# A change to a kernel

A Trainium2 kernel in raw Bass. Each change is traced through the code before it is run; then its result is given, and at the end why.

## The inputs

From the reference program:

~~~python
kernel_name = 'mk_adaln_ffn_d1_seqx_r2_032373'
_drawn_inputs = setup_inputs
def setup_inputs(seed: int=0):
    np.random.seed(seed)
    _w = jnp.asarray
    def _rec_inputs():
        import jax
        import jax.numpy as jnp
        _rk = jax.random.key(seed)
        x = -0.000125 + 0.9999 * jax.random.normal(jax.random.fold_in(_rk, 1), (2, 2048, 512), jnp.float32)
        _lenS = 2048 - jax.random.randint(jax.random.fold_in(_rk, 7), (2,), 0, max(1, 2048 // 4) + 1, jnp.int32)
        _lenS2 = 2048 - jax.random.randint(jax.random.fold_in(_rk, 8), (2,), 0, max(1, 2048 // 4) + 1, jnp.int32)
        cond_1024 = jax.random.uniform(jax.random.fold_in(_rk, 11), (2, 512), jnp.float32, 0.0, 0.999927)
        return (x, cond_1024)
    x, cond_1024 = _rec_inputs()
    def _L0_cond_setup():
        import jax, jax.numpy as jnp
        import numpy as np
        DT = 0.001
        key = jax.random.key(seed)
        k1, k2 = jax.random.split(key)
        inputs = jax.random.normal(k1, (16, 1024, 512), dtype=jnp.float32)
        initial_state = jax.random.uniform(k2, (16, 512), dtype=jnp.float32)
        return {'inputs': inputs, 'initial_state': initial_state}
    _L0_cond_all = _L0_cond_setup()
    _L0_cond_in = {k: v for k, v in _L0_cond_all.items() if k in ()}
    del _L0_cond_all
    def _L0_ffn_setup():
        import jax, jax.numpy as jnp
        import numpy as np
        B, S, D = (4, 1024, 512)
        N_EXPERTS, EXPERT_SIZE = (16, 128)
        WIDTH = N_EXPERTS * EXPERT_SIZE
        key = jax.random.key(seed)
        k_x, k_w1, k_w2, k_g = jax.random.split(key, 4)
        x = jax.random.normal(k_x, (B, S, D), dtype=jnp.float32)
        w1 = jax.random.normal(k_w1, (D, WIDTH), dtype=jnp.float32) / np.sqrt(D).astype(np.float32)
        b1 = jnp.zeros((WIDTH,), dtype=jnp.float32)
        w2 = jax.random.normal(k_w2, (WIDTH, D), dtype=jnp.float32) / np.sqrt(WIDTH).astype(np.float32)
        b2 = jnp.zeros((D,), dtype=jnp.float32)
        return {'x': x, 'w1': w1, 'b1': b1, 'w2': w2, 'b2': b2}
    _L0_ffn_all = _L0_ffn_setup()
    _L0_ffn_in = {k: v for k, v in _L0_ffn_all.items() if k in ('w1', 'b1', 'w2', 'b2')}
    del _L0_ffn_all
    return {'x': x, 'cond_1024': cond_1024, 'L0_ffn_w1': _L0_ffn_in['w1'], 'L0_ffn_b1': _L0_ffn_in['b1'], 'L0_ffn_w2': _L0_ffn_in['w2'], 'L0_ffn_b2': _L0_ffn_in['b2']}
def setup_inputs(seed=0):
    import zlib
    import numpy as np
    out = dict(_drawn_inputs(seed))
    spreads = {'L0_ffn_b1': (0.0, 0.8), 'L0_ffn_b2': (0.0, 0.8)}
    factors = {}
    for name, (base, spread) in spreads.items():
        noise = np.random.default_rng([zlib.crc32(name.encode()), seed]).standard_normal(out[name].shape)
        drawn = base * np.exp(spread * noise) if base else spread * noise
        out[name] = jnp.asarray(drawn.astype(out[name].dtype))
    for name, factor in factors.items():
        out[name] = (out[name] * factor).astype(out[name].dtype)
    return out
~~~

## The kernel

This version passes the check below. Parts that the changes do not touch are left out, as marked.

~~~python
from contextlib import ExitStack
import numpy as np
import concourse.bass as bass
from concourse import mybir
ALU = mybir.AluOpType
ACT = mybir.ActivationFunctionType
AXIS = mybir.AxisListType
F32 = mybir.dt.float32
BF16 = mybir.dt.bfloat16
I32 = mybir.dt.int32
P = 128
DT = 0.001
PER_DT = float(np.float32(1.0 / float(np.float32(DT))))
def spike_ffn(nc, x, x_turned, cond, cond_cols, w1, w1_turned, w2_rows, b1_cols, b2, out):
    B, S, D = x.shape
    F = w1.shape[1]
    BLK = S // P
    DC = D // P
    FC = F // P
    NE = B * DC
    ROWS = B * S
    XQ = 4
    TQ = BLK // XQ
    XH = 8
    TH = BLK // XH
    WQ = 4
    W1_GROUPS = ((0, 1), (1, 3), (3, 5), (5, 7), (7, 9), (9, 11), (11, 13), (13, 16))
    W2_GROUPS = ((0, 1), (1, 3), (3, 6), (6, 9), (9, 12), (12, 14), (14, 16))
    WARM = 8
    BY_HAND = 11
    FAR = 4.0 * ROWS
    NEVER = 1.0e30
    assert BLK == 16 and D == 512 and B == 2 and F == 2048
    x_blk = x.rearrange("b (p t) d -> b p t d", t=BLK)
    out_blk = out.rearrange("b (p t) d -> b p t d", t=BLK)
    out_rows = out.rearrange("b s d -> (b s) d")
    x_rows = x.rearrange("b s d -> (b s) d")
    x_sixteen = x_turned.rearrange("b d (k t) -> (b d k) t", t=BLK)
    def piece(q):
        return slice(q * TQ, (q + 1) * TQ)
    with ExitStack() as ctx:
        def sb(name, shape, dt=F32):
            return ctx.enter_context(nc.sbuf_tensor(name, shape, dt))
        def sem(name):
            return ctx.enter_context(nc.semaphore(name))
        def psum(name, banks=1):
            return ctx.enter_context(nc.psum_tensor(name, [P, banks * 512], F32))
        x_sb = [sb(f"x_sb{b}", [P, BLK, D]) for b in range(B)]
        table_hidden = sb("table_hidden", [P, FC, D])
        w2_sb = sb("w2_sb", [P, FC, D])
        w1_sb = sb("w1_sb", [P, DC, F])
        total_two = sb("total_two", [P, TH, D])
        total = [sb(f"total{b}", [P, D]) for b in range(B)]
        block_sum = sb("block_sum", [P, B, DC, P + 1])
        under = [sb(f"under{b}", [P, DC, P]) for b in range(B)]
        idle_part = sb("idle_part", [P, D])
        idle_row = sb("idle_row", [P, D])
        b2_row = sb("b2_row", [P, D])
        block_hot = [sb(f"block_hot{b}", [P, DC, P], BF16) for b in range(B)]
        block_hot_t = [sb(f"block_hot_t{b}", [P, DC, P], BF16) for b in range(B)]
        token_under = sb("token_under", [P, NE, BLK + 1], BF16)
        token_hot = sb("token_hot", [P, NE, BLK], BF16)
        many = [sb(f"many{b}", [P, BLK]) for b in range(B)]
        many_run = [sb(f"many_run{b}", [P, BLK], BF16) for b in range(B)]
        grid = [sb(f"grid{b}", [P, 2 * BLK], BF16) for b in range(B)]
        member_run = [sb(f"member_run{b}", [P, DC], BF16) for b in range(B)]
        place_hot = [sb(f"place_hot{b}", [P, DC, P], BF16) for b in range(B)]
        facts_high = sb("facts_high", [P, NE, 3], BF16)
        facts_low = sb("facts_low", [P, NE, 3], BF16)
        w1_at = [sb(f"w1_at{b}", [P, 1], I32) for b in range(B)]
        place_fact = [sb(f"place_fact{b}", [P, 2]) for b in range(B)]
        place_slot = [sb(f"place_slot{b}", [P, P]) for b in range(B)]
        spk_t = sb("spk_t", [P, DC, P])
        ident = sb("ident", [P, P])
        ident_b = sb("ident_b", [P, P], BF16)
        ones_b = sb("ones_b", [P, P], BF16)
        upper_b = sb("upper_b", [P, P], BF16)
        up_to = sb("up_to", [P, P])
        ones = sb("ones", [P, P])
        token_keep = sb("token_keep", [P, DC * BLK], BF16)
        b1_col = sb("b1_col", [P, FC])
        relu_b1 = sb("relu_b1", [P, FC])
        minus_relu_b1 = sb("minus_relu_b1", [P, FC])
        start_c = sb("start_c", [P, NE])
        goal = sb("goal", [P, 2, NE])
        half_ulp = sb("half_ulp", [P, 2, NE])
        start_t = sb("start_t", [P, 2, NE])
        below = sb("below", [P, 2, NE])
        theta_p = sb("theta_p", [P, 2, NE])
        theta_q = sb("theta_q", [P, 2, NE])
        theta_c = sb("theta_c", [P, 2, NE])
        theta = sb("theta", [P, 2, NE])
        theta_sum = sb("theta_sum", [P, 2, NE])
        part_i = sb("part_i", [P, 1], I32)
        name_i = sb("name_i", [P, P + 1], I32)
        name_f = sb("name_f", [P, P + 1])
        block_name = name_f[:, 0:P]
        slot_name = name_f[:, 1:P + 1]
        sixteen_i = sb("sixteen_i", [P, NE], I32)
        sixteen_f = sb("sixteen_f", [P, NE])
        blocks_under = sb("blocks_under", [P, NE])
        sum_at = sb("sum_at", [P, NE])
        sixteen_at = sb("sixteen_at", [P, NE], I32)
        rates = sb("rates", [P, NE, BLK])
        climb = sb("climb", [P, NE, BLK])
        slot_part = sb("slot_part", [P, DC, BLK])
        count_part = sb("count_part", [P, NE, BLK])
        met = sb("met", [P, NE])
        is_member = sb("is_member", [P, NE])
        place = sb("place", [P, NE])
        row_at = sb("row_at", [P, NE])
        not_single = sb("not_single", [P, NE])
        to_single = sb("to_single", [P, NE], I32)
        none_far = sb("none_far", [P, 1])
        from_general = sb("from_general", [P, 1], I32)
        general_x = sb("general_x", [P, D])
# ... lines 117 to 182 left out
        first_columns_ready = sem("first_columns_ready")
        table_hidden_ready = sem("table_hidden_ready")
        table_summed = sem("table_summed")
        table_rows_ready = sem("table_rows_ready")
        totals_ready = sem("totals_ready")
        totals_summed = sem("totals_summed")
        blocks_compared = sem("blocks_compared")
        sums_ready = sem("sums_ready")
        idle_part_cleared = sem("idle_part_cleared")
        b2_first_in = sem("b2_first_in")
        idle_part_ready = sem("idle_part_ready")
        idle_term_ready = sem("idle_term_ready")
        idle_hand_ready = sem("idle_hand_ready")
        sixteen_listed = sem("sixteen_listed")
        sixteen_got = [sem(f"sixteen_got{b}") for b in range(B)]
        token_ready = sem("token_ready")
        blocks_picked = sem("blocks_picked")
        blocks_turned = sem("blocks_turned")
        blocks_copied = sem("blocks_copied")
        tokens_counted = sem("tokens_counted")
        general_run = sem("general_run")
        general_before = sem("general_before")
        general_numbered = sem("general_numbered")
        given_back = sem("given_back")
        members_counted = sem("members_counted")
        members_before = sem("members_before")
        places_ready = sem("places_ready")
        places_summed = sem("places_summed")
        places_listed = sem("places_listed")
        slots_placed = sem("slots_placed")
        rows_summed = sem("rows_summed")
        singles_listed = sem("singles_listed")
        general_listed = sem("general_listed")
        general_got = sem("general_got")
        odd_ready = sem("odd_ready")
        checks_summed = sem("checks_summed")
        redo_ready = sem("redo_ready")
        idle_summed = sem("idle_summed")
        idle_copied = sem("idle_copied")
        idle_added = [[sem(f"idle_added{b}_{q}") for q in range(XQ)] for b in range(B)]
        idle_stored = [sem(f"idle_stored{b}") for b in range(B)]
        hidden_summed = sem("hidden_summed")
        hidden_ready = sem("hidden_ready")
        out_summed = sem("out_summed")
        row_ready = sem("row_ready")
        singles_scattered = sem("singles_scattered")
        general_scattered = sem("general_scattered")
        again_init_in = sem("again_init_in")
        again_turned = sem("again_turned")
        again_at_ready = sem("again_at_ready")
        again_got = sem("again_got")
        again_spk_ready = sem("again_spk_ready")
        again_spk_turned = sem("again_spk_turned")
        again_spk_copied = sem("again_spk_copied")
        again_hidden_summed = sem("again_hidden_summed")
        again_hidden_ready = sem("again_hidden_ready")
        again_out_summed = sem("again_out_summed")
        again_row_ready = sem("again_row_ready")
        again_scattered = sem("again_scattered")
        passed = sem("passed")
        loop_step = sem("loop_step")
        def over(ap, n):
            return ap.rearrange("p (t o) -> p t o", o=1).to_broadcast([P, ap.shape[1], n])
        def along(ap, m):
            return ap.rearrange("p (o k) -> p o k", o=1).to_broadcast([P, m, ap.shape[1]])
        def own(b):
            return slice(b * DC, (b + 1) * DC)
        w1_group = [g for g, (begin, end) in enumerate(W1_GROUPS) for _ in range(begin, end)]
        w2_group = [g for g, (begin, end) in enumerate(W2_GROUPS) for _ in range(begin, end)]
        def redo_count(eng):
            return eng.value_load(redo_i[0:1, 0:1], min_val=1, max_val=BLK + 1)
        block = ctx.enter_context(nc.Block())
        @block.sync
        def _(sp):
            def load_w1_turned(g):
                begin, end = W1_GROUPS[g]
                sp.dma_start(table_hidden[:, begin:end, :], w1_turned[:, begin:end, :]).then_inc(w1_turned_in[g], 16)
            def load_w2(g):
                begin, end = W2_GROUPS[g]
                sp.dma_start(w2_sb[:, begin:end, :], w2_rows[:, begin:end, :]).then_inc(w2_in[g], 16)
            def load_x(h):
                b, half = h // XH, h % XH
                tokens = slice(half * TH, (half + 1) * TH)
                sp.dma_start(x_sb[b][:, tokens, :], x_blk[b, :, tokens, :]).then_inc(x_in[b][half], 16)
            def store_idle(b, q):
                sp.wait_ge(idle_added[b][q], 1)
                sp.dma_start(out_blk[b, :, piece(q), :], x_sb[b][:, piece(q), :]).then_inc(idle_stored[b], 16)
            load_w1_turned(0)
            load_w2(0)
            load_w1_turned(1)
            load_w2(1)
            sp.dma_start(start_c[:, :], cond_cols).then_inc(start_in, 16)
            load_w2(2)
            load_w1_turned(2)
            for g in range(3, 7):
                load_w2(g)
            for g, begin, end in ((3, 0, 2), (4, 2, 7), (5, 7, 12)):
                for h in range(begin, end):
                    load_x(h)
                load_w1_turned(g)
            for h in range(12, 16):
                load_x(h)
            load_w1_turned(6)
            load_w1_turned(7)
            sp.dma_start(b2_row[:, :], b2.rearrange("(o d) -> o d", o=1).to_broadcast([P, D])).then_inc(b2_in, 16)
            for b in range(B):
                for q in range(XQ):
                    store_idle(b, q)
            for b in range(B):
                sp.wait_ge(idle_stored[b], 16 * XQ)
            sp.wait_ge(singles_scattered, 16 * NE)
            sp.wait_ge(general_scattered, 16)
        @block.gpsimd
        def _(pool):
            steps = [0]
            def chain(ins):
                steps[0] += 1
                ins.then_inc(pool_step, 1)
                pool.wait_ge(pool_step, steps[0])
            chain(pool.memset(ones[:, :], 1.0))
            pool.sem_inc(ones_ready, 1)
            chain(pool.memset(ident[:, :], 0.0))
            chain(pool.memset(ident_b[:, :], 0.0))
            chain(pool.memset(ones_b[:, :], 1.0))
            pool.iota(part_i[:, :], pattern=[[1, 1]], base=0, channel_multiplier=1).then_inc(const_ready, 1)
            pool.iota(name_i[:, :], pattern=[[1, P + 1]], base=0, channel_multiplier=0).then_inc(const_ready, 1)
            pool.iota(sixteen_i[:, :], pattern=[[P * P, NE]], base=0, channel_multiplier=P).then_inc(const_ready, 1)
            pool.affine_select(out=up_to[:, :], in_=ones[:, :], compare_op=ALU.is_ge, fill=0.0, base=0,
                               pattern=[[1, P]], channel_multiplier=-1).then_inc(const_ready, 1)
            pool.wait_ge(first_columns_ready, 1)
            pool.affine_select(out=ident[:, :], in_=ident[:, :], compare_op=ALU.not_equal, fill=1.0, base=0,
                               pattern=[[-1, P]], channel_multiplier=1).then_inc(const_ready, 1)
            pool.affine_select(out=ident_b[:, :], in_=ident_b[:, :], compare_op=ALU.not_equal, fill=1.0, base=0,
                               pattern=[[-1, P]], channel_multiplier=1).then_inc(const_ready, 1)
            pool.affine_select(out=upper_b[:, :], in_=ones_b[:, :], compare_op=ALU.is_gt, fill=0.0, base=0,
                               pattern=[[1, P]], channel_multiplier=-1).then_inc(const_ready, 1)
            def rise_levels():
                pool.wait_ge(goals_ready, 1)
                pool.wait_ge(start_in, 16)
                chain(pool.tensor_copy(start_t[:, :, :], along(start_c[:, :], 2)))
                chain(pool.tensor_tensor(below[:, :, :], start_t[:, :, :], goal[:, :, :], ALU.subtract))
                chain(pool.tensor_tensor(below[:, :, :], below[:, :, :], half_ulp[:, :, :], ALU.add))
                chain(pool.tensor_scalar(theta_p[:, :, :], below[:, :, :], -(1.0 - 2.0 ** -24), None, ALU.mult))
                chain(pool.tensor_scalar(theta_q[:, :, :], below[:, :, :], -1.0, None, ALU.mult))
                chain(pool.tensor_scalar(theta[:, :, :], theta_q[:, :, :], 2.0 ** -24 * (1 + 2.0 ** -10), None, ALU.mult))
                chain(pool.tensor_tensor(theta[:, :, :], theta[:, :, :], theta_q[:, :, :], ALU.add))
                for guess in (theta_q, theta_p):
                    chain(pool.tensor_tensor(theta_c[:, :, :], guess[:, :, :], start_t[:, :, :], ALU.add))
                    chain(pool.tensor_tensor(theta_c[:, :, :], theta_c[:, :, :], goal[:, :, :], ALU.subtract))
                    chain(pool.tensor_scalar(theta_c[:, :, :], theta_c[:, :, :], 0.0, None, ALU.is_ge))
                    chain(pool.tensor_tensor(guess[:, :, :], guess[:, :, :], theta_c[:, :, :], ALU.mult))
                    chain(pool.tensor_scalar(theta_c[:, :, :], theta_c[:, :, :], -1.0, 1.0, ALU.mult, ALU.add))
                    chain(pool.tensor_tensor(theta[:, :, :], theta[:, :, :], theta_c[:, :, :], ALU.mult))
                    chain(pool.tensor_tensor(theta[:, :, :], theta[:, :, :], guess[:, :, :], ALU.add))
                chain(pool.tensor_scalar(theta_sum[:, :, :], theta[:, :, :], PER_DT, None, ALU.mult))
                chain(pool.tensor_scalar(theta_c[:, 0, :], theta[:, 0, :], 0.0, NEVER, ALU.is_le, ALU.mult))
                chain(pool.tensor_tensor(theta_sum[:, 0, :], theta_sum[:, 0, :], theta_c[:, 0, :], ALU.add))
            def names():
                pool.wait_ge(const_ready, 3)
                chain(pool.tensor_copy(name_f[:, :], name_i[:, :]))
                chain(pool.tensor_copy(facts_low[:, :, 0:1].rearrange("p e o -> p (e o)"), part_i[:, :].to_broadcast([P, NE])))
                chain(pool.tensor_copy(sixteen_f[:, :], sixteen_i[:, :]))
            rise_levels()
            names()
            pool.sem_inc(levels_ready, 1)
            for k in range(1, FC - BY_HAND):
                pool.wait_ge(idle_term_ready, k + 1)
                chain(pool.tensor_tensor(idle_term[0], idle_term[0], idle_term[k], ALU.add))
            pool.wait_ge(idle_hand_ready, 1)
            pool.tensor_tensor(idle_part[:, :], idle_part[:, :], idle_term[0], ALU.add).then_inc(idle_part_ready, 1)
            last_row = pool.to_reg(ROWS - 1)
            def get_sixteens(b):
                pool.wait_ge(sixteen_listed, b + 1)
                for c in range(DC):
                    col = b * DC + c
                    pool.indirect_dma_start(out=rates[:, col, :], out_offset=None, in_=x_sixteen,
                                            in_offset=bass.IndirectOffsetOnAxis(ap=sixteen_at[:, col:col + 1], axis=0)
                                            ).then_inc(sixteen_got[b], 16)
            def get_w1(b):
                pool.wait_ge(places_listed, b + 1)
                pool.indirect_dma_start(out=w1_got_rows[b], out_offset=None, in_=w1,
                                        in_offset=bass.IndirectOffsetOnAxis(ap=w1_at[b][:, :], axis=0)
                                        ).then_inc(w1_got[b], 16)
            def add_row(to, row):
                pool.indirect_dma_start(out=out_rows, out_offset=bass.IndirectOffsetOnAxis(ap=to, axis=0),
                                        in_=row, in_offset=None, bounds_check=last_row, oob_is_err=False,
                                        compute_op=ALU.add).then_inc(singles_scattered, 16)
            def add_idle(b, begin, end):
                for t in range(begin, end):
                    pool.wait_ge(x_summed[b], t // TH + 1)
                    last = pool.tensor_tensor(x_sb[b][:, t, :], x_sb[b][:, t, :], idle_row[:, :], ALU.add)
                    if t % TQ == TQ - 1:
                        last.then_inc(idle_added[b][t // TQ], 1)
            pool.wait_ge(idle_copied, 1)
            add_idle(0, 0, 6)
            get_sixteens(0)
            add_idle(0, 6, 12)
            get_sixteens(1)
            get_w1(0)
            get_w1(1)
            pool.wait_ge(general_listed, 1)
            pool.indirect_dma_start(out=general_x[:, :], out_offset=None, in_=x_rows,
                                    in_offset=bass.IndirectOffsetOnAxis(ap=from_general[:, :], axis=0)
                                    ).then_inc(general_got, 16)
            add_idle(1, 12, 16)
            pool.wait_ge(singles_listed, 1)
            for b in range(B):
                pool.wait_ge(idle_stored[b], 16 * XQ)
                for c in range(DC):
                    col = b * DC + c
                    pool.wait_ge(table_rows_ready, c + 1)
                    add_row(to_single[:, col:col + 1], table_row[c])
            pool.wait_ge(redo_ready, 1)
            redo = redo_count(pool)
            pool.wait_ge(row_ready, 1)
            pool.indirect_dma_start(out=out_rows, out_offset=bass.IndirectOffsetOnAxis(ap=to_general[:, :], axis=0),
                                    in_=new_row, in_offset=None, bounds_check=last_row, oob_is_err=False
                                    ).then_inc(general_scattered, 16)
            with pool.If(redo > 1):
                pool.wait_ge(singles_scattered, 16 * NE)
                pool.wait_ge(general_scattered, 16)
                pool.dma_start(w1_sb[:, :, :], w1.rearrange("(c p) f -> p c f", p=P)).then_inc(w1_in, 16)
                pool.dma_start(own_init, cond.rearrange("(o b) d -> o b d", o=1).to_broadcast([P, B, D])).then_inc(
                    again_init_in, 16)
                for b in range(B):
                    with pool.Fori(1, redo) as tile:
                        pool.wait_ge(again_at_ready, tile + b * BLK)
                        pool.sem_inc(passed, 1)
                        pool.indirect_dma_start(out=own_x, out_offset=None, in_=x_rows,
                                                in_offset=bass.IndirectOffsetOnAxis(ap=own_at_i[:, :], axis=0)
                                                ).then_inc(again_got, 16)
                        pool.wait_ge(again_row_ready, tile + b * BLK)
                        pool.sem_inc(passed, 1)
                        pool.indirect_dma_start(out=out_rows,
                                                out_offset=bass.IndirectOffsetOnAxis(ap=own_at_i[:, :], axis=0),
                                                in_=own_row, in_offset=None, bounds_check=last_row,
                                                oob_is_err=False).then_inc(again_scattered, 16)
                        pool.wait_ge(again_scattered, tile * 16 + b * BLK * 16)
                        pool.sem_inc(passed, 1)
                    pool.sem_inc(passed, 1)
                pool.sem_inc(passed, 1)
        @block.scalar
        def _(act):
            steps = [0]
            def chain(ins):
                steps[0] += 1
                ins.then_inc(act_step, 1)
                act.wait_ge(act_step, steps[0])
            act.dma_start(b1_col[:, :], b1_cols).then_inc(b1_in, 16)
            def table_chunk(m, part):
                act.wait_ge(w1_turned_in[w1_group[m]], 16)
                weights = table_hidden[:, m, part]
                chain(act.activation(weights, weights, ACT.Relu, bias=b1_col[:, m:m + 1], scale=PER_DT))
                act.activation(weights, weights, ACT.Identity, bias=minus_relu_b1[:, m:m + 1]).then_inc(table_hidden_ready, 1)
            def idle_product(k):
                m = BY_HAND + k
                act.wait_ge(w2_in[w2_group[m]], 16)
                act.activation(idle_term[k], w2_sb[:, m, :], ACT.Copy, scale=relu_b1[:, m:m + 1]).then_inc(idle_term_ready, 1)
            def copy_blocks(b):
                act.wait_ge(blocks_turned, b + 1)
                act.activation(block_hot_t[b][:, :, :], ps_small[:, :].rearrange("p (c k) -> p c k", c=DC),
                               ACT.Copy).then_inc(blocks_copied, 1)
            def copy_sums(b):
                act.wait_ge(blocks_compared, b + 1)
                act.activation(block_sum[:, b, :, 1:P + 1], ps_turn[:, :].rearrange("p (c k) -> p c k", c=DC),
                               ACT.Copy).then_inc(sums_ready, 1)
            act.wait_ge(idle_part_cleared, 1)
            act.dma_start(idle_part[0:1, :], b2.rearrange("(o d) -> o d", o=1)).then_inc(b2_first_in, 16)
            act.wait_ge(b1_in, 16)
            act.activation(relu_b1[:, :], b1_col[:, :], ACT.Relu).then_inc(relu_b1_ready, 1)
            act.wait_ge(b1_ready, 1)
            for c in range(1, DC):
                table_chunk(0, slice(c * P, (c + 1) * P))
            for half in range(2):
                table_chunk(1, slice(half * 2 * P, (half + 1) * 2 * P))
            for m in range(2, FC):
                table_chunk(m, slice(0, D))
                if 2 <= m <= 4:
                    for k in range(max(0, 2 * m - 5), 2 * m - 3):
                        idle_product(k)
                if m == 6:
                    act.wait_ge(idle_summed, 1)
# ... lines 465 to 473 left out
            def relu_hidden(m, summed, count, ready):
                act.wait_ge(summed, count)
                act.activation(hidden[m], ps_hidden[m % 2][:, 0:P], ACT.Relu,
                               bias=b1_col[:, m:m + 1], scale=PER_DT).then_inc(ready, 1)
# ... lines 478 to 498 left out
        def _(dve):
            steps = [0]
            def chain(ins):
                steps[0] += 1
                ins.then_inc(dve_step, 1)
                dve.wait_ge(dve_step, steps[0])
# ... lines 505 to 519 left out
            def first_columns():
                dve.wait_ge(b1_in, 16)
                dve.tensor_scalar(minus_relu_b1[:, :], b1_col[:, :], -1.0, 0.0, ALU.mult, ALU.min).then_inc(b1_ready, 1)
                dve.wait_ge(w1_turned_in[0], 16)
                weights = table_hidden[:, 0, 0:P]
                chain(dve.tensor_scalar(weights, weights, PER_DT, b1_col[:, 0:1], ALU.mult, ALU.add))
                dve.wait_ge(b1_ready, 1)
                dve.tensor_scalar(weights, weights, 0.0, minus_relu_b1[:, 0:1], ALU.max, ALU.add).then_inc(
                    first_columns_ready, 1)
            def idle_by_hand(m):
                if m == 0:
                    dve.wait_ge(relu_b1_ready, 1)
                    dve.wait_ge(b2_first_in, 16)
                dve.wait_ge(w2_in[w2_group[m]], 16)
                step = dve.scalar_tensor_tensor(out=ps_idle[:, :] if m < BY_HAND - 1 else idle_part[:, :],
                                                in0=w2_sb[:, m, :], scalar=relu_b1[:, m:m + 1],
                                                in1=ps_idle[:, :] if m > 0 else idle_part[:, :], op0=ALU.mult, op1=ALU.add)
                if m < BY_HAND - 1:
                    chain(step)
                else:
                    step.then_inc(idle_hand_ready, 1)
            def block_totals(b, begin, end):
# ... lines 542 to 544 left out
                for h in range(begin, end):
                    dve.wait_ge(x_in[b][h], 16)
                    tokens = x_sb[b][:, h * TH:(h + 1) * TH, :]
                    if h == 0:
                        step = dve.tensor_scalar(sums, tokens, 0.0, None, ALU.max)
                    else:
                        step = dve.scalar_tensor_tensor(out=sums if h < XH - 1 else total_two[:, :, :], in0=tokens, scalar=0.0,
                                                        in1=sums, op0=ALU.max, op1=ALU.add)
                    step.then_inc(x_summed[b], 1)
# ... lines 554 to 557 left out
            def find_blocks(b):
                mine = own(b)
                dve.wait_ge(levels_ready, 1)
                dve.wait_ge(totals_summed, b + 1)
                chain(dve.tensor_tensor(under[b][:, :, :], ps_turn[:, :].rearrange("p (c k) -> p c k", c=DC),
                                        over(theta_sum[:, 0, mine], P), ALU.is_lt))
                dve.sem_inc(blocks_compared, 1)
                chain(dve.tensor_reduce(blocks_under[:, mine], under[b][:, :, :], AXIS.X, ALU.add))
                dve.scalar_tensor_tensor(out=sixteen_at[:, mine], in0=blocks_under[:, mine], scalar=float(P - 1),
                                         in1=sixteen_f[:, mine], op0=ALU.min, op1=ALU.add).then_inc(sixteen_listed, 1)
            def find_sums(b):
                mine = own(b)
                dve.wait_ge(sums_ready, b + 1)
                chain(dve.scalar_tensor_tensor(out=under[b][:, :, :], in0=under[b][:, :, :], scalar=DT,
                                               in1=block_sum[:, b, :, 1:P + 1], op0=ALU.mult, op1=ALU.mult))
                chain(dve.tensor_reduce(sum_at[:, mine], under[b][:, :, :], AXIS.X, ALU.max))
            def pick_blocks(b):
                dve.tensor_tensor(block_hot[b][:, :, :], over(blocks_under[:, own(b)], P), along(block_name, DC),
                                  ALU.is_equal).then_inc(blocks_picked, 1)
                chain(dve.tensor_scalar(facts_high[:, own(b), 2:3].rearrange("p e o -> p (e o)"), blocks_under[:, own(b)],
                                        float(BLK), float(b * S), ALU.mult, ALU.add))
# ... lines 579 to 591 left out
            def find_general(b):
                dve.wait_ge(tokens_counted, b + 1)
                chain(dve.tensor_scalar(many[b][:, :], ps_counts[b], 1.5, None, ALU.is_gt))
                chain(dve.tensor_tensor_scan(many_run[b][:, :], ones[:, 0:BLK], many[b][:, :], 0.0, ALU.mult, ALU.add))
                chain(dve.tensor_copy(grid[b][:, BLK:2 * BLK], ps_counts[b]))
                dve.sem_inc(general_run, 1)
            def number_general(b):
                dve.wait_ge(general_before, b + 1)
                chain(dve.scalar_tensor_tensor(out=grid[b][:, 0:BLK], in0=many_run[b][:, :], scalar=ps_before[b],
                                               in1=many[b][:, :], op0=ALU.add, op1=ALU.mult))
                dve.sem_inc(general_numbered, 1)
            def find_slots(b):
                mine = own(b)
                dve.wait_ge(given_back, b + 1)
                chain(dve.tensor_tensor(slot_part[:, :, :], ps_back[:, mine, 0:BLK], token_hot[:, mine, :], ALU.mult))
                with nc.allow_low_precision(reason="whole numbers that the type holds"):
                    chain(dve.tensor_reduce(facts_high[:, mine, 1:2].rearrange("p e o -> p (e o)"), slot_part[:, :, :],
                                            AXIS.X, ALU.add))
            def count_members(b):
                mine = own(b)
                chain(dve.tensor_scalar(is_member[:, mine], facts_high[:, mine, 1:2].rearrange("p e o -> p (e o)"), 0.5, None,
                                        ALU.is_gt))
                chain(dve.tensor_tensor_scan(member_run[b][:, :], ones[:, 0:DC], is_member[:, mine], 0.0, ALU.mult, ALU.add))
                dve.sem_inc(members_counted, 1)
                with nc.allow_low_precision(reason="whole numbers that the type holds"):
                    chain(dve.tensor_reduce(facts_low[:, mine, 2:3].rearrange("p e o -> p (e o)"),
                                            token_under[:, mine, 1:BLK], AXIS.X, ALU.add))
            def place_members(b):
                mine = own(b)
                dve.wait_ge(members_before, b + 1)
                chain(dve.scalar_tensor_tensor(out=place[:, mine], in0=member_run[b][:, :], scalar=ps_members[b],
                                               in1=is_member[:, mine], op0=ALU.add, op1=ALU.mult))
                chain(dve.tensor_tensor(place_hot[b][:, :, :], over(place[:, mine], P), along(slot_name, DC), ALU.is_equal))
                dve.sem_inc(places_ready, 1)
            def list_places(b):
                dve.wait_ge(places_summed, b + 1)
                dve.tensor_copy(w1_at[b][:, :], ps_places[b][:, 0:1]).then_inc(places_listed, 1)
                dve.tensor_copy(place_fact[b][:, 1:2], ps_places[b][:, 2:3])
                dve.tensor_scalar(place_slot[b][:, :], slot_name, ps_places[b][:, 1:2], None, ALU.is_equal).then_inc(
                    slots_placed, 1)
            def list_singles():
                chain(dve.tensor_tensor(count_part[:, :, :], ps_back[:, :, BLK:2 * BLK], token_hot[:, :, :], ALU.mult))
                chain(dve.tensor_reduce(met[:, :], count_part[:, :, :], AXIS.X, ALU.add))
                chain(dve.tensor_tensor(row_at[:, :], facts_high[:, :, 2:3].rearrange("p e o -> p (e o)"),
                                        facts_low[:, :, 2:3].rearrange("p e o -> p (e o)"), ALU.add))
                chain(dve.tensor_scalar(not_single[:, :], met[:, :], 1.0, FAR, ALU.not_equal, ALU.mult))
                dve.tensor_tensor(to_single[:, :], row_at[:, :], not_single[:, :], ALU.add).then_inc(singles_listed, 1)
            def find_odd():
                dve.tensor_tensor(over_two[:, :].rearrange("p (b c) -> p b c", b=B), block_sum[:, :, :, P],
                                  theta_sum[:, 1, :].rearrange("p (b c) -> p b c", b=B), ALU.is_ge)
                chain(dve.tensor_scalar(under_zero[:, :], start_c[:, :], 0.0, float(2 * P), ALU.is_lt, ALU.mult))
                chain(dve.scalar_tensor_tensor(out=over_two[:, :], in0=over_two[:, :], scalar=float(2 * P), in1=under_zero[:, :],
                                               op0=ALU.mult, op1=ALU.add))
                chain(dve.tensor_reduce(checks[:, 3:4], over_two[:, :], AXIS.X, ALU.add))
            def count_crowd():
                chain(dve.tensor_tensor(checks[:, 0:1], many_run[0][:, BLK - 1:BLK], many_run[1][:, BLK - 1:BLK], ALU.add))
                for b in range(B):
                    chain(dve.tensor_copy(checks[:, b + 1:b + 2], member_run[b][:, DC - 1:DC]))
                dve.sem_inc(odd_ready, 1)
            def list_general():
                dve.wait_ge(rows_summed, 1)
                chain(dve.tensor_scalar(slot_count[:, :], ps_rows[:, 0:1], 1.0, None, ALU.max))
                chain(dve.reciprocal(slot_count[:, :], slot_count[:, :]))
                chain(dve.tensor_scalar(slot_row[:, :], ps_rows[:, 1:2], slot_count[:, 0:1], None, ALU.mult))
                chain(dve.tensor_scalar(none_far[:, :], ps_rows[:, 0:1], 0.5, FAR, ALU.is_lt, ALU.mult))
                dve.tensor_copy(from_general[:, :], slot_row[:, :])
                dve.tensor_tensor(to_general[:, :], slot_row[:, :], none_far[:, :], ALU.add).then_inc(general_listed, 1)
            def judge():
                dve.wait_ge(checks_summed, 1)
                chain(dve.tensor_scalar(crowd[:, :], ps_checks[:, 0:4], P + 0.5, float(BLK), ALU.is_gt, ALU.mult))
                chain(dve.tensor_reduce(redo_f[:, :], crowd[:, :], AXIS.X, ALU.max))
                dve.tensor_scalar(redo_i[:, :], redo_f[:, :], 1.0, None, ALU.add).then_inc(redo_ready, 1)
            def add_idle(b, begin, end):
                dve.wait_ge(idle_copied, 1)
                tokens = x_sb[b][:, begin:end, :]
                last = dve.tensor_tensor(tokens, tokens, along(ps_idle[:, :], end - begin), ALU.add)
                if end % TQ == 0:
                    last.then_inc(idle_added[b][end // TQ - 1], 1)
            first_columns()
            for m in range(BY_HAND):
                idle_by_hand(m)
            block_totals(0, 0, XH)
            block_totals(1, 0, 2)
            find_blocks(0)
            block_totals(1, 2, 6)
            find_sums(0)
            block_totals(1, 6, XH)
            pick_blocks(0)
            find_blocks(1)
            find_tokens(0)
            pick_blocks(1)
            find_general(0)
            find_sums(1)
            number_general(0)
            find_slots(0)
            count_members(0)
            place_members(0)
            find_tokens(1)
            list_places(0)
            find_general(1)
            number_general(1)
            find_odd()
            find_slots(1)
            count_members(1)
            place_members(1)
            list_places(1)
            add_idle(0, 12, 16)
            list_singles()
            count_crowd()
            list_general()
            add_idle(1, 0, 4)
            add_idle(1, 4, 8)
            add_idle(1, 8, 12)
            judge()
            dve.wait_ge(general_got, 16)
            dve.wait_ge(b2_in, 16)
            chain(dve.tensor_tensor(general_x[:, :], general_x[:, :], b2_row[:, :], ALU.add))
            dve.wait_ge(out_summed, 1)
            dve.tensor_tensor(new_row, ps_out[:, :], general_x[:, :], ALU.add).then_inc(row_ready, 1)
            def loop_chain(ins):
                ins.then_inc(loop_step, 1)
                dve.wait_ge(loop_step, 1)
                dve.sem_clear(loop_step)
            def round_down(to, sums):
                loop_chain(dve.tensor_copy(own_near, sums))
                loop_chain(dve.tensor_tensor(to, own_near, sums, ALU.is_gt))
                loop_chain(dve.tensor_tensor(to, own_near, to, ALU.subtract))
            def again_spikes(b, tile):
                dve.sem_inc(again_at_ready, 1)
                dve.wait_ge(again_got, tile * 16 + b * BLK * 16)
                loop_chain(dve.tensor_scalar(own_rate, own_x, 0.0, DT, ALU.max, ALU.mult))
                loop_chain(dve.tensor_tensor(own_run, own_run, own_rate, ALU.add))
                loop_chain(dve.tensor_tensor(own_rate, own_run, own_before, ALU.add))
                loop_chain(dve.tensor_tensor(own_rate, own_rate, own_init[:, b, :], ALU.add))
                round_down(own_floor, own_rate)
                loop_chain(dve.tensor_tensor(own_floor, own_floor, end_floor, ALU.min))
                loop_chain(dve.tensor_tensor(own_rate, end_floor, own_floor, ALU.subtract))
                loop_chain(dve.scalar_tensor_tensor(out=own_floor, in0=own_rate, scalar=is_last[:, 0:1], in1=own_floor,
                                                    op0=ALU.mult, op1=ALU.add))
                loop_chain(dve.tensor_tensor(own_spk, own_floor, old_floor, ALU.subtract))
                dve.sem_inc(again_spk_ready, 1)
                loop_chain(dve.tensor_copy(old_floor, own_floor))
                loop_chain(dve.tensor_scalar(own_token[:, :], own_token[:, :], 1.0, None, ALU.add))
                loop_chain(dve.tensor_scalar(is_last[:, :], own_token[:, :], BLK - 1.0, None, ALU.is_equal))
                dve.wait_ge(again_out_summed, tile + b * BLK)
                loop_chain(dve.tensor_tensor(own_row, ps_out[:, :], b2_row[:, :], ALU.add))
                loop_chain(dve.tensor_tensor(own_row, own_row, own_x, ALU.add))
                dve.sem_inc(again_row_ready, 1)
                dve.wait_ge(again_scattered, tile * 16 + b * BLK * 16)
                loop_chain(dve.tensor_scalar(own_at[:, :], own_at[:, :], 1.0, None, ALU.add))
                loop_chain(dve.tensor_copy(own_at_i[:, :], own_at[:, :]))
            dve.wait_ge(redo_ready, 1)
            redo = redo_count(dve)
            for b in range(B):
                dve.wait_ge(idle_stored[b], 16 * XQ)
            with dve.If(redo > 1):
                dve.wait_ge(again_init_in, 16)
                for b in range(B):
                    dve.wait_ge(again_turned, b + 1)
                    loop_chain(dve.tensor_scalar(own_before, ps_turn[:, :], DT, None, ALU.mult))
                    loop_chain(dve.tensor_scalar(own_after, ps_met[:, :], DT, None, ALU.mult))
                    loop_chain(dve.tensor_tensor(own_rate, own_before, own_init[:, b, :], ALU.add))
                    round_down(old_floor, own_rate)
                    loop_chain(dve.tensor_tensor(own_rate, own_after, own_init[:, b, :], ALU.add))
                    round_down(end_floor, own_rate)
                    loop_chain(dve.memset(own_run, 0.0))
                    loop_chain(dve.memset(own_token[:, :], 0.0))
                    loop_chain(dve.memset(is_last[:, :], 0.0))
                    loop_chain(dve.tensor_scalar(own_at[:, :], part_i[:, :], float(BLK), float(b * S), ALU.mult, ALU.add))
                    loop_chain(dve.tensor_copy(own_at_i[:, :], own_at[:, :]))
                    with dve.Fori(1, redo) as tile:
                        again_spikes(b, tile)
                    dve.sem_inc(passed, 1)
                dve.sem_inc(passed, 1)
            dve.sem_inc(passed, 1)
        @block.tensor
        def _(pe):
            def parts_ready(m, end):
                if m == 0:
                    return end - 1
                return DC - 1 + (end + 1) // 2 if m == 1 else DC + m
            def table_part(m, begin, end):
                if m == 0 and end == 1:
                    pe.wait_ge(first_columns_ready, 1)
                else:
                    pe.wait_ge(table_hidden_ready, parts_ready(m, end))
                pe.wait_ge(w2_in[w2_group[m]], 16)
                for c in range(begin, end):
                    last = pe.matmul(ps_table[c][:, :], table_hidden[:, m, c * P:(c + 1) * P], w2_sb[:, m, :],
                                     start=(m == 0), stop=(m == FC - 1))
                if end == DC:
                    last.then_inc(table_summed, 1)
            def table_chunk(m):
                table_part(m, 0, DC)
            def sum_idle():
                pe.wait_ge(idle_part_ready, 1)
                pe.matmul(ps_idle[:, :], ones[:, :], idle_part[:, :], start=True, stop=True).then_inc(idle_summed, 1)
            def sum_totals(b):
                pe.wait_ge(totals_ready, b + 1)
                if b > 0:
                    pe.wait_ge(sums_ready, b)
                else:
                    pe.wait_ge(const_ready, 4)
                for c in range(DC):
                    last = pe.matmul(ps_turn[:, c * P:(c + 1) * P], total[b][:, c * P:(c + 1) * P], up_to[:, :],
                                     start=True, stop=True)
                last.then_inc(totals_summed, 1)
            def turn_blocks(b):
                pe.wait_ge(blocks_picked, b + 1)
                if b == 0:
                    pe.wait_ge(const_ready, 6)
                else:
                    pe.wait_ge(blocks_copied, b)
                for c in range(DC):
                    last = pe.matmul(ps_small[:, c * P:(c + 1) * P], block_hot[b][:, c, :], ident_b[:, :], start=True, stop=True)
                last.then_inc(blocks_turned, 1)
            def count_tokens(b):
                pe.wait_ge(token_ready, b + 1)
                for c in range(DC):
                    last = pe.matmul(ps_counts[b], block_hot[b][:, c, :], token_hot[:, b * DC + c, :],
                                     start=(c == 0), stop=(c == DC - 1))
                last.then_inc(tokens_counted, 1)
            def count_before(b):
                pe.wait_ge(general_run, b + 1)
                pe.wait_ge(const_ready, 7)
                last = pe.matmul(ps_before[b], upper_b[:, :], many_run[b][:, BLK - 1:BLK], start=True, stop=(b == 0))
                if b > 0:
                    last = pe.matmul(ps_before[b], ones_b[:, :], many_run[0][:, BLK - 1:BLK], start=False, stop=True)
                last.then_inc(general_before, 1)
            def give_back(b):
                pe.wait_ge(general_numbered, b + 1)
                pe.wait_ge(blocks_copied, b + 1)
                for c in range(DC):
                    last = pe.matmul(ps_back[:, b * DC + c, :], block_hot_t[b][:, c, :], grid[b][:, :], start=True, stop=True)
                last.then_inc(given_back, 1)
            def count_members(b):
                pe.wait_ge(members_counted, b + 1)
                pe.wait_ge(sums_ready, B)
                pe.matmul(ps_members[b], upper_b[:, :], member_run[b][:, DC - 1:DC], start=True, stop=True).then_inc(
                    members_before, 1)
            def sum_places(b):
                pe.wait_ge(places_ready, b + 1)
                for facts in (facts_high, facts_low):
                    for c in range(DC):
                        last = pe.matmul(ps_places[b], place_hot[b][:, c, :], facts[:, b * DC + c, :],
                                         start=(facts is facts_high and c == 0), stop=(facts is facts_low and c == DC - 1))
                last.then_inc(places_summed, 1)
            def sum_rows():
                pe.wait_ge(slots_placed, B)
                for b in range(B):
                    last = pe.matmul(ps_rows, place_slot[b][:, :], place_fact[b][:, :], start=(b == 0), stop=(b == B - 1))
                last.then_inc(rows_summed, 1)
            def general_first(m):
                if m >= 2:
                    pe.wait_ge(hidden_ready, m - 1)
                for b in range(B):
                    last = pe.matmul(ps_hidden[m % 2][:, 0:P], w1_got_rows[b][:, m * P:(m + 1) * P], place_slot[b][:, :],
                                     start=(b == 0), stop=(b == B - 1))
                last.then_inc(hidden_summed, 1)
            def general_second(m):
                if m == 0:
                    pe.wait_ge(table_rows_ready, 1)
                pe.wait_ge(hidden_ready, m + 1)
                last = pe.matmul(ps_out[:, :], hidden[m], w2_sb[:, m, :], start=(m == 0), stop=(m == FC - 1))
                if m == FC - 1:
                    last.then_inc(out_summed, 1)
            def sum_checks():
                pe.wait_ge(odd_ready, 1)
                pe.wait_ge(table_rows_ready, DC)
                pe.matmul(ps_checks[:, 0:4], ones[:, :], checks[:, :], start=True, stop=True).then_inc(checks_summed, 1)
            def first_layer(ready, base):
                for m in range(FC):
                    if m >= 2:
                        pe.wait_ge(ready, base + m - 1)
                    for c in range(DC):
                        last = pe.matmul(ps_hidden[m % 2][:, 0:P], w1_sb[:, c, m * P:(m + 1) * P],
                                         spk_t[:, c, :], start=(c == 0), stop=(c == DC - 1))
                    yield last
            def second_layer(ready, base):
                for m in range(FC):
                    pe.wait_ge(ready, base + m + 1)
                    last = pe.matmul(ps_out[:, :], hidden[m], w2_sb[:, m, :], start=(m == 0), stop=(m == FC - 1))
                return last
# ... lines 875 to 959 left out
def kernel(**inputs):
# ... lines 961 to 965 left out
    B, S, D = x.shape
# ... lines 967 to 978 left out
    for name, value in layouts.items():
        a = np.ascontiguousarray(value)
        arrays[f"in_{name}"] = a
        args.append(nc.dram_tensor(f"in_{name}", a.shape, mybir.dt.from_np(a.dtype), kind="ExternalInput").ap())
    out = nc.dram_tensor("out", (B, S, D), mybir.dt.float32, kind="ExternalOutput").ap()
# ... lines 984 to 987 left out
~~~

## The check

Each version is built for the chip and then run in the instruction-level simulator with its race detector on. The run must end, and the outputs must be finite and agree with the reference within bounds. A version can fail by a data race, a semaphore race, a deadlock, NaN or inf, wrong values, a read of memory that it has not written, or a refusal by the build. The simulator fills memory that was never written with NaN and refuses most reads of bytes that still belong to an earlier tile.

## Change 1, to the kernel above

~~~diff
--- before.py
+++ after.py
@@ -376,7 +376,7 @@
             pool.wait_ge(idle_copied, 1)
             add_idle(0, 0, 6)
             get_sixteens(0)
-            add_idle(0, 6, 12)
+            add_idle(0, 6, 10)
             get_sixteens(1)
             get_w1(0)
             get_w1(1)
@@ -695,10 +695,11 @@
             count_members(1)
             place_members(1)
             list_places(1)
-            add_idle(0, 12, 16)
             list_singles()
             count_crowd()
             list_general()
+            add_idle(0, 10, 12)
+            add_idle(0, 12, 16)
             add_idle(1, 0, 4)
             add_idle(1, 4, 8)
             add_idle(1, 8, 12)
~~~

### Trace

1. The diff, hunk by hunk.
 - Pool hunk: `add_idle(0, 6, 12)` becomes `add_idle(0, 6, 10)`. Pool no longer updates `x_sb[0]` tokens 10 and 11, ahead of `get_sixteens(1)`.
 - DVE hunk: `add_idle(0, 12, 16)` moves from before `list_singles()` to after `list_general()`, preceded by a new `add_idle(0, 10, 12)`. These touch `x_sb[0]` tokens 10..15, `ps_idle`, `idle_added[0][2]` and `idle_added[0][3]`.

2. Coverage of batch 0. Pool handles 0..5 and 6..9; DVE handles 10..11 and 12..15. Every token gets the idle row once, and no slice overlaps. Values are sound if the stores come after the adds.

3. Increments, by hand, with `TQ = 4`. Pool increments only under `if t % TQ == TQ - 1`. Trips t=0..5 raise `idle_added[0][0]` at t=3. Trips 6, 7, 8, 9 raise `idle_added[0][1]` at t=7. Formerly t=11 raised `idle_added[0][2]`; now t=8 and t=9 carry no increment. On DVE, end=12 gives 12 % 4 == 0, so `idle_added[0][12 // 4 - 1]` is index 2, raised once. End=16 raises index 3 once. All four waits in `store_idle(0, q)` can be met, and each semaphore has one increment.

4. Could the run stop? SP waits in order 0, 1, 2, 3 and now reaches piece 2 only after `list_general`. That function waits on `rows_summed`, which comes from `sum_rows`, which waits on `slots_placed`. None of these waits for an idle store. Pool's `add_idle(1, 12, 16)` follows `general_listed`, raised in `list_general` before the new calls. No printed cycle appears.

5. Operands of the new DVE call: `x_sb[0][:, 10:12, :]` is fp32 SBUF [128, 2, 512], and `ps_idle` is one PSUM input broadcast over 2. The Trainium skill allows VectorE one tensor input from PSUM. The wait on `idle_copied` remains. DVE issued the reads in `block_totals` earlier and waited there on `x_in`, so the tokens are loaded.

6. The moved list work: `list_singles` now directly follows `list_places(1)`. Its `ps_back` input was waited for in `find_slots(1)`, and its SBUF facts were written by chained DVE steps. `add_idle` wrote none of its inputs. Its bank neighbours are in the omitted PSUM layout, so nothing is claimed there; no wait was attached to the moved call that these reads used.

7. Who orders Pool's tokens 8 and 9 before the store of piece 2? The store is `sp.wait_ge(idle_added[b][q], 1)` and then a DMA reading `x_sb[0][:, 8:12, :]`. The increment now comes from a DVE instruction that touched only 10..11. Its own completion says nothing of Pool. A path must run from Pool's t=9 add to DVE's t=10..11 add.

8. Candidate paths. The last Pool increment in batch 0 is at t=7, before t=8. After t=9, Pool issues `get_sixteens(1)`, `get_w1(0)` and `get_w1(1)`; their increments belong to the DMAs. `find_tokens(1)` presumably waits on `sixteen_got[1]`, though those lines are omitted. Granting that, DVE learns that gathers issued after t=9 have landed. Is that a completion of the t=9 add? Between them stands only `pool.wait_ge(sixteen_listed, b + 1)`, a wait on DVE, not on Pool's own add. The Trainium skill's GPSIMD page says Pool instructions are no barrier between Q7 cores: completion gates whoever waits on that instruction's semaphore, and a core may begin the next instruction while others still write. A later gather therefore does not prove that all 128 partitions of tokens 8 and 9 are written.

9. A later signal? `add_idle(1, 12, 16)` raises `idle_added[1][3]` at t=15, and in-order Pool completion would cover t=9 there. SP waits for that only at the final store, after the piece 2 store has been issued. It comes too late.

10. Other Pool additions stay covered: t=4..6 precede the marked t=7 on the same engine, and that is an engine increment, not a DMA's. Batch 1 pieces are wholly DVE or wholly Pool. Only piece 2 of batch 0 is split between two engines.

11. Weighing: in time, the gathers and the long DVE chain make Pool's adds nearly certain to have landed, so wrong values are unlikely. The missing order is a write by Pool against a DMA read issued by SP on tokens 8 and 9. A detector that credits a gather with Pool's earlier work would let it pass; one that follows completion semaphores reports it. Forecast: a data race on `x_sb[0]` at the store of piece 2.

Verdict before the run: it fails with a data race (chance of passing: 33 in 100).

### Result

The version failed with a data race.

~~~text
RaceCondition: Single-core race (core 0)
READ(x_sb0) without proper synchronization with prior op WRITE(x_sb0) which is Pool instruction #61, but this READ is only synchronized with Pool instructions through #60. The current op is SDMA packets on HWDGE queue of SP (qSPDynamicHW) engines 0,1,2,3,4,5,6,7,8,9,10,11,12,13,14,15 (#35 on engine 0).
Prior Instruction I-233 :  PL TensorTensor wait:S[x_summed0]>=5 out=[dt.float32@x_sb0_set+4096:[[8192, 128], [1, 512]]] in=[dt.float32@x_sb0_set+4096:[[8192, 128], [1, 512]], dt.float32@idle_row_set:[[512, 128], [1, 512]]] op=AluOpType.add 
Current Instruction I-90 :  SP DMACopy wait:S[idle_added0_2]>=1 out=[dt.float32@out_set+4096:[[8192, 128], [1, 2048]]] in=[dt.float32@x_sb0_set+4096:[[8192, 128], [1, 2048]]] queue=qSPDynamicHW mode=Copy oob_is_err=True cce_op=AluOpType.bypass single_packet=False ant_dge_precooked=True  update:S[idle_stored0]+=16
~~~

## Trying a fix

Step 7 found this fault. Pool #61 is the token 8 add: offset 4096 is 8 times 512, and `x_summed0>=5` is 8 // 2 + 1. SP's piece 2 store waits only for `idle_added0_2>=1`, raised by DVE, and is ordered through Pool #60. Pool must signal token 9.

~~~diff
--- before.py
+++ after.py
@@ -266,5 +266,5 @@
                 sp.dma_start(x_sb[b][:, tokens, :], x_blk[b, :, tokens, :]).then_inc(x_in[b][half], 16)
             def store_idle(b, q):
-                sp.wait_ge(idle_added[b][q], 1)
+                sp.wait_ge(idle_added[b][q], 2 if (b, q) == (0, 2) else 1)
                 sp.dma_start(out_blk[b, :, piece(q), :], x_sb[b][:, piece(q), :]).then_inc(idle_stored[b], 16)
             load_w1_turned(0)
@@ -372,5 +372,5 @@
                     pool.wait_ge(x_summed[b], t // TH + 1)
                     last = pool.tensor_tensor(x_sb[b][:, t, :], x_sb[b][:, t, :], idle_row[:, :], ALU.add)
-                    if t % TQ == TQ - 1:
+                    if t % TQ == TQ - 1 or (b, t) == (0, 9):
                         last.then_inc(idle_added[b][t // TQ], 1)
             pool.wait_ge(idle_copied, 1)
~~~

Pool's token 9 add and DVE's tokens 10..11 add each raise `idle_added[0][2]` once, so the wait for 2 needs both, in either order. Token 8 is covered by the later Pool add, as tokens 4..6 are by token 7. No other piece changes its count. The risks are a left-out use of that semaphore and a second fault behind this one; both seem small, since every printed reader of batch 0 waits for the stores. Chance of passing: 91 in 100.

The patched version passed the check.

The pass bears out the count of 2: SP's store of piece 2 now needs Pool's token 9 add and DVE's add. It cures the fault and gives up no part of the change; it was not run on a chip. The forecast's "every printed reader of batch 0 waits for the stores" is false: `block_totals(0, 0, XH)` reads `x_sb[0]` before them. A Pool semaphore awaited before DVE's `add_idle(0, 10, 12)` would be another place.

## Why change 1 failed

The Trainium skill's GPSIMD page says that a Pool instruction's completion gates what waits on its semaphore and does not hold back the next Pool instruction; here SP's wait was met by DVE's increment, and the message shows the store ordered only through Pool #60. Before the change, Pool's t=11 add raised `idle_added[0][2]` and covered tokens 8..11. The long DVE work between Pool's writes of tokens 8 and 9 and the store in the failing version makes loss on a chip improbable; no chip run shows it.

The trace in hindsight. The forecast of a data race was right. Steps 7 and 8 decided it, and both hold: DVE's increment does not vouch for Pool's t=8 and t=9 adds, and later gathers do not prove those adds complete. Step 8 rested on a guess about `find_tokens(1)`, whose lines are omitted, and step 6 left the PSUM neighbours open. The message bears on step 11's doubt whether the detector credits a gather with Pool's earlier adds: if `find_tokens(1)` waits on the gathers as step 8 supposes, it does not here. With both engines counted, the patched version passed, so no second fault lay behind this one in the check.

To carry over. When part of a stored piece moves from one engine to another, check that each engine's last write to that piece is still ordered before the store: for example by an increment from that write or from a later compute instruction of the same engine, which the store awaits directly or through another engine that has waited for it. Where several engines each raise one semaphore by 1, in either order, the wait's count must demand them all.
